# A change to a kernel

A Trainium2 kernel in raw Bass. Each change is traced through the code before it is run; then its result is given, and at the end why.

## The inputs

The reference program's inputs, by name, type and shape:

~~~text
L0_attn_x_bld: float32 [8, 512, 256]
L0_attn_Wq: float32 [256, 16, 64]
L0_attn_Wkv_down: float32 [256, 64]
L0_attn_Wk_up: float32 [64, 16, 64]
L0_attn_Wv_up: float32 [64, 16, 64]
L0_attn_Wout: float32 [16, 64, 256]
L0_ffn_gate_w: float32 [256, 16]
L0_ffn_gate_b: float32 [16]
L0_ffn_shared_wg: float32 [256, 128]
L0_ffn_shared_wu: float32 [256, 128]
L0_ffn_shared_wd: float32 [128, 256]
L0_ffn_experts_wg: float32 [16, 256, 128]
L0_ffn_experts_wu: float32 [16, 256, 128]
L0_ffn_experts_wd: float32 [16, 128, 256]
L1_attn_W_DQ: float32 [128, 16]
L1_attn_W_UQ: float32 [16, 128]
L1_attn_W_DKV: float32 [256, 16]
L1_attn_W_UKV: float32 [32, 256]
L1_attn_W_QR: float32 [64, 16]
L1_attn_W_KR: float32 [64, 16]
L1_attn_W_O: float32 [16, 16]
L1_attn_q_norm_w: float32 [16]
L1_attn_k_norm_w: float32 [16]
L1_ffn_W_fc: float32 [1024, 256]
L1_ffn_W_proj: float32 [256, 1024]
~~~

## The kernel

This version passes the check below. Parts that the changes do not touch are left out, as marked.

~~~python
from contextlib import ExitStack
import numpy as np
import concourse.bass as bass
from concourse import mybir
from concourse.alu_op_type import AluOpType as ALU
F32 = mybir.dt.float32
R32 = mybir.dt.float32r
U32 = mybir.dt.uint32
I32 = mybir.dt.int32
ACT = mybir.ActivationFunctionType
AX = mybir.AxisListType
P = 128
B, L, D = 8, 512, 256
KT = D // P
TT = L // P
NT = B * TT
H = 16
LD = 64
NPAIR = H // 2
E, I = 16, 128
NW = E + 1
HD = D // H
# ... lines 23 to 30 left out
QOFF = [P * i * (i + 1) // 2 for i in range(TT + 1)]
TRI = QOFF[TT]
SGROUP = [[0, 1], [2], [3]]
SCOL = [0, P, 0, 0]
# ... lines 35 to 38 left out
class Held:
    def __init__(self, nc, ctx, stage):
        self.nc, self.ctx, self.stage, self.sems = nc, ctx, stage, []
        ctx.callback(self.clear)
    def clear(self):
        self.nc.clear_and_free_semaphores(self.sems)
        self.nc.all_engine_barrier()
    def sb(self, name, shape, dt=F32):
        return self.ctx.enter_context(self.nc.sbuf_tensor(f"{self.stage}_{name}", shape, dt))
    def ps(self, name):
        return self.ctx.enter_context(self.nc.psum_tensor(f"{self.stage}_{name}", [P, 512], F32))
    def sem(self, name, from1=False):
        self.sems.append(self.nc.alloc_semaphore(f"{self.stage}_{name}" + ("_from1" if from1 else "")))
        return self.sems[-1]
def due(value):
    return not isinstance(value, int) or value > 0
BACK0 = 3
# ... lines 56 to 62 stand in the diff
        wvo = S.sb("wvo", [P, NPAIR, D])
        wdn2 = S.sb("wdn2", [P, KT, 2, LD])
# ... lines 65 to 167 stand in the diff
        kl = [S.sb(f"kl{j}", [P, L], R32) for j in range(2)]
        latv = [S.sb(f"latv{j}", [P, TT, LD]) for j in range(2)]
# ... lines 170 to 179 stand in the diff
            [S.sem(f"qdma{p}{c}") for c in range(2)] for p in range(2)]
        s_lat, s_v, s_q, s_y, s_out = S.sem("lat"), S.sem("v"), S.sem("q"), S.sem("y"), S.sem("out")
        s_kh, s_latv, s_qhi, s_yc = S.sem("kh"), S.sem("latv"), S.sem("qhi"), S.sem("yc")
# ... lines 183 to 188 left out
        def batch_at(n, step):
            b, left = divmod(n - step, H)
# ... lines 191 to 201 left out
        with nc.Block() as blk:
            @blk.sync
            def _(sp):
                def load_x(b):
                    sp.wait_ge(s_q, NPAIR * (b - 1))
                    if b >= 2:
                        sp.wait_ge(s_v, b - 1)
                    sp.dma_start(xT[b % 2][:], A["xT"][b:b + 1, :, :].rearrange("o (k p) t -> p (o k) t", p=P)
                                 ).then_inc(s_xT, 16)
                def load_tokens(b):
                    sp.dma_start(X[:, b * TT:(b + 1) * TT, :], A["x"][b:b + 1, :, :].rearrange("o (t p) d -> p (o t) d", p=P)
                                 ).then_inc(s_xtok, 16)
                def low_words(g):
                    for c in range(2):
                        sp.wait_ge(s_qlo, 2 * g + c + 1)
# ... lines 217 to 222 stand in the diff
                        low_words(pair_ahead(n))
                    if batch_at(n, LOAD_X) is not None and batch_at(n, LOAD_X) + 1 < B:
                        load_x(batch_at(n, LOAD_X) + 1)
                    if batch_at(n, LOAD_TOKENS) is not None:
# ... lines 227 to 234 stand in the diff
                        last = pe.matmul(ps_kv[:], wdn2[:, k, :, :], xT[b % 2][:, k, :],
                                         start=k == 0, stop=k == KT - 1)
                    last.then_inc(s_lat, 1)
# ... lines 238 to 243 stand in the diff
                        last = pe.matmul(ps_q[:], wqk[:, k, P * p:P * (p + 1)], xT[b % 2][:, k, :],
                                         start=k == 0, stop=k == KT - 1)
                    last.then_inc(s_q, 1)
                def scores(n):
                    b, g, c = n // H, n // 2, n % 2
                    pe.wait_ge(s_qhi, n + 1)
# ... lines 250 to 255 stand in the diff
                        for i in tiles:
                            keys = P * (i + 1)
                            to = ps_score[grp][:, SCOL[i]:SCOL[i] + keys]
                            q = qs[:, g % 2, c, P * i:P * (i + 1)]
                            pe.matmul(to, q, kh[b % 2][:, 0:keys], start=True, stop=False)
                            last = pe.matmul(to, q, kl[b % 2][:, 0:keys], start=False, stop=True)
# ... lines 262 to 267 stand in the diff
                                pe.wait_ge(s_pt_dve, n)
                        elif grp == 1:
                            if n >= 1:
# ... lines 271 to 273 left out
                        for k, i in [(k, i) for k in TGROUPS[grp] for i in range(k, TT)]:
                            col = TCOL[k] - TGCOL[grp] + P * (i - k)
                            last = pe.transpose(ps_trans[(3 * n + grp) % 2][:, col:col + P],
                                                prob[:, n % 4, QOFF[i] + P * k:QOFF[i] + P * (k + 1)], C.ident[:])
                        last.then_inc(s_trans, 1)
                def attend(g):
                    pe.wait_ge(s_pt_act, 2 * (2 * g + 2))
# ... lines 281 to 286 stand in the diff
                            at = TCOL[k]
                            last = pe.matmul(ps_y[LD * c:LD * (c + 1), P * k:L], latv[g // NPAIR % 2][:, k, :],
                                             probT[:, (2 * g + c) % 4, at:at + L - P * k],
                                             start=k == 0, stop=k == TT - 1)
                    last.then_inc(s_y, 1)
                def values(b):
                    pe.wait_ge(s_kl, b + 1)
                    for t in range(TT):
                        for k in range(KT):
                            last = pe.matmul(ps_kv[:, LD * t:LD * (t + 1)], xT[b % 2][:, k, P * t:P * (t + 1)],
                                             wdn2[:, k, 0, :], start=k == 0, stop=k == KT - 1)
                    last.then_inc(s_v, 1)
                def out(b, t):
                    if t == 0:
                        pe.wait_ge(s_yc, NPAIR * (b + 1))
# ... lines 302 to 310 left out
                        pe.wait_ge(s_max, TT * NHEAD0)
                    for p in range(NPAIR):
# ... lines 313 to 323 stand in the diff
                        latent(batch_at(n, START) + 1)
                    if pair_ahead(n) is not None:
# ... lines 326 to 334 left out
            @blk.scalar
            def _(act):
                def keys(b):
                    act.wait_ge(s_lat, b + 1)
                    if b >= 2:
                        act.wait_ge(s_score, 3 * H * (b - 1))
                    act.activation(kh[b % 2][:], ps_kv[:], ACT.Copy).then_inc(s_kh, 1)
                def q_high(g):
                    act.wait_ge(s_q, g + 1)
                    for c in range(2):
                        rows = slice(LD * c, LD * (c + 1))
                        act.activation(qs[rows, g % 2, c, :], ps_q[rows, :], ACT.Copy).then_inc(s_qhi, 1)
                def exps(n):
                    for i in range(TT):
                        act.wait_ge(s_max, TT * n + i + 1)
                        at = prob[:, n % 4, QOFF[i]:QOFF[i + 1]]
                        act.activation(at, at, ACT.Exp, scale=-1.0, bias=negmax[:, n % 4, i:i + 1],
                                       accum_out=rowsum[:, n % 4, i:i + 1]).then_inc(s_exp, 1)
                def copy_turned(n, grp):
                    act.wait_ge(s_trans, 3 * n + grp + 1)
                    act.activation(probT[:, n % 4, TGCOL[grp]:TGCOL[grp] + TGLEN[grp]],
                                   ps_trans[(3 * n + grp) % 2][:, 0:TGLEN[grp]], ACT.Copy).then_inc(s_pt_act, 1)
                def keep_values(b):
                    act.wait_ge(s_v, b + 1)
                    if b >= 2:
                        act.wait_ge(s_y, NPAIR * (b - 1))
                    act.activation(latv[b % 2][:], ps_kv[:, 0:TT * LD].rearrange("p (t c) -> p t c", t=TT),
                                   ACT.Copy).then_inc(s_latv, 1)
                def outputs(g):
                    act.wait_ge(s_y, g + 1)
# ... lines 365 to 372 stand in the diff
                    if 1 <= n <= NHEAD0:
                        exps(n - 1)
# ... lines 375 to 382 left out
                    if batch_at(n, KEEP_VALUES) is not None:
                        keep_values(batch_at(n, KEEP_VALUES))
            @blk.vector
            def _(dve):
                def keys(b):
                    dve.wait_ge(s_kh, b + 1)
                    if b >= 2:
                        dve.wait_ge(s_score, 3 * H * (b - 1))
                    dve.tensor_tensor(kl[b % 2][:], ps_kv[:], kh[b % 2][:].bitcast(F32), ALU.subtract
                                      ).then_inc(s_kl, 1)
                def q_low(g):
                    for c in range(2):
                        rows = slice(LD * c, LD * (c + 1))
# ... lines 396 to 398 left out
                def mask_max(n):
                    for grp, tiles in enumerate(SGROUP):
                        dve.wait_ge(s_score, n * 3 + grp + 1)
# ... lines 402 to 408 left out
                def copy_turned(n, grp):
                    dve.wait_ge(s_trans, 3 * n + grp + 1)
                    dve.tensor_copy(probT[:, n % 4, TGCOL[grp]:TGCOL[grp] + TGLEN[grp]],
                                    ps_trans[(3 * n + grp) % 2][:, 0:TGLEN[grp]]).then_inc(s_pt_dve, 1)
                def normalise(n):
# ... lines 414 to 416 left out
                    for i in range(TT):
                        at = prob[:, n % 4, QOFF[i]:QOFF[i + 1]]
                        dve.tensor_scalar(at, at, recip[:, n % 4, i:i + 1], None, ALU.mult).then_inc(s_norm, 1)
                def add(b, t):
# ... lines 421 to 425 left out
                    at = X[:, b * TT + t, :]
                    dve.tensor_tensor(at, out_bank(b, t)[:, 0:D], at, ALU.add).then_inc(s_sum, 1)
# ... lines 428 to 431 left out
                def write(b):
                    dve.wait_ge(s_rstd, b + 1)
                    for t in range(TT):
# ... lines 435 to 447 stand in the diff
                        normalise(n - 2)
                    if pair_ahead(n) is not None:
# ... lines 450 to 452 left out
                    if batch_at(n, WRITE) is not None and batch_at(n, WRITE) < B - 1:
                        write(batch_at(n, WRITE))
# ... lines 455 to 460 stand in the diff
                    pool.tensor_scalar(rstd[:], mv[:, :, 1], LN_EPS, None, ALU.add).then_inc(s_var, 1)
                    pool.wait_ge(s_var, b + 1)
                    pool.tensor_tensor(rstd[:], rstd[:], C.minus_half[:, 0:TT], ALU.pow).then_inc(s_rstd, 1)
NS = 80
SLOTS = NS * P
GT = 4
# ... lines 467 to 474 left out
class Features:
    def __init__(self, S, C, X):
        self.C, self.X = C, X
        self.tok = [S.sb(f"tok{j}", [P, GT, D]) for j in range(2)]
        self.xs = [S.sb(f"xs{j}", [P, KT, GL]) for j in range(2)]
        self.ps = [S.ps(f"ps_turn{k}") for k in range(KT)]
        self.s_tok, self.s_turn, self.s_xs = S.sem("tok"), S.sem("turn"), S.sem("xs")
        self.passed = S.sem("tok_pass")
    def fetch(self, pool, g, j):
# ... lines 484 to 487 left out
        pool.tensor_copy(self.tok[j][:], self.X[:, bass.ds(g * GT, GT), :]).then_inc(self.s_tok, 1)
# ... lines 489 to 497 left out
    def keep(self, act, g, j):
        for k in range(KT):
            act.wait_ge(self.s_turn, g * KT + k + 1)
            act.activation(self.xs[j][:, k, :], self.ps[k][:], ACT.Copy).then_inc(self.s_xs, 1)
class ExpertStore:
    def __init__(self, nc, ctx, C):
        S = Held(nc, ctx, "es")
# ... lines 505 to 509 left out
        self.before = S.sb("before", [P, P])
# ... lines 511 to 513 left out
        self.s_w, self.s_small = S.sem("w"), S.sem("small")
        self.rows = nc.dram_tensor("token_rows", (NT * P, D), F32).ap()
        self.Y = nc.dram_tensor("slot_out", (SLOTS, D), F32).ap()
    def part(self, pool, A, b):
        if b == 0:
            small = [(self.gate[:], A["gate_w"].rearrange("(k p) e -> p k e", p=P)),
                     (self.shared_gu[:, :, 0, :], A["swg"].rearrange("(k p) i -> p k i", p=P)),
                     (self.shared_gu[:, :, 1, :], A["swu"].rearrange("(k p) i -> p k i", p=P)),
                     (self.shared_d[:], A["swd"]), (self.bias[:], A["gate_b"]),
                     (self.iota[:], A["iota"]), (self.tiota[:], A["tiota"]),
                     (self.before[:], A["before"]), (self.thr[:], A["thr"]),
                     (self.cols[:], A["cols"]), (self.token[:], A["token"]),
                     (self.lower[:], A["lower"])]
            for dst, src in small:
                pool.dma_start(dst, src).then_inc(self.s_small, 16)
            self.small = 16 * len(small)
        wgu = self.wgu[:].rearrange("p e (k c i) -> p e k c i", k=KT, c=2)
        for e in range(b * E // B, (b + 1) * E // B):
            for c, src in enumerate(("ewg", "ewu")):
                pool.dma_start(wgu[:, e, :, c, :], A[src][e].rearrange("(k p) i -> p k i", p=P)
                               ).then_inc(self.s_w, 16)
            pool.dma_start(self.wd[:, e, :], A["ewd"][e]).then_inc(self.s_w, 16)
    def ready(self, eng):
        eng.wait_ge(self.s_w, 16 * 3 * E)
def route_and_share(nc, X, base, slot, weight, tile_expert, source, z, s_z, C, ES):
    with ExitStack() as ctx:
        S = Held(nc, ctx, "mr")
        bias, iota, tiota, before, thr, lower = (
            ES.bias, ES.iota, ES.tiota, ES.before, ES.thr, ES.lower)
# ... lines 543 to 554 left out
        tiles, first, after = S.sb("tiles", [P, E]), S.sb("first", [P, E]), S.sb("after", [P, E])
# ... lines 556 to 575 left out
        s_rows, s_within, s_row_hot, s_hit, s_tile_hot, s_inv, s_source = (
            S.sem(n) for n in ("rows", "within", "row_hot", "hit", "tile_hot", "inv", "source"))
# ... lines 578 to 599 left out
        with nc.Block() as blk:
            @blk.sync
            def _(sp):
                rows = ES.rows.rearrange("(t p) d -> p t d", p=P)
                for g in range(NG):
                    sp.dma_start(rows[:, tiles_of(g), :], X[:, tiles_of(g), :]).then_inc(s_rows, 16)
                sp.wait_ge(s_rows, 16 * NG)
            @blk.gpsimd
            def _(pool):
                for g in range(SHARED):
                    product(pool, g)
                pool.wait_ge(s_source, 1)
                pool.wait_ge(s_rows, 16 * NG)
                for n in range(NFIRST):
                    pool.indirect_dma_start(z[n][:], None, ES.rows,
                                            bass.IndirectOffsetOnAxis(source[:, n:n + 1], 0)
                                            ).then_inc(s_z[n], 16)
            @blk.tensor
            def _(pe):
                pe.wait_ge(ES.s_small, ES.small)
# ... lines 620 to 701 left out
            def _(act):
                def keep(g):
                    for k in range(KT):
                        act.wait_ge(s_turn, KT * g + k + 1)
                        act.activation(xs[:, k, g * GL:(g + 1) * GL], ps_turn[k][:], ACT.Copy).then_inc(s_xs, 1)
# ... lines 707 to 711 left out
                def parts(g):
# ... lines 713 to 718 left out
                    act.activation(lin[j][:], ps_u[j][:], ACT.Copy).then_inc(s_lin, 1)
                def results(g):
                    for c in range(2):
                        act.wait_ge(s_down, 2 * g + c + 1)
                        act.activation(base[:, g * GT + 2 * c:g * GT + 2 * c + 2, :],
                                       ps_d[c][:].rearrange("p (t d) -> p t d", d=D), ACT.Copy).then_inc(s_kept, 1)
# ... lines 725 to 731 left out
                def tiles_hot(g):
# ... lines 733 to 735 left out
                    for t in range(GT):
                        last = act.activation(tile_hot[g % NRING][:, 2 * t:2 * t + 2, :],
                                              hit[g % 2][:, 2 * t:2 * t + 2, :], ACT.Copy,
                                              scale=ES.token[:, g * GT + t:g * GT + t + 1])
# ... lines 740 to 750 left out
            def _(dve):
                done = [0]
                def do(ins):
                    done[0] += 1
                    ins.then_inc(s_v, 1)
# ... lines 756 to 792 left out
                dve.wait_ge(ES.s_small, ES.small)
# ... lines 794 to 839 left out
def experts(nc, X, base, tile_expert, source, z, s_z, C, ES):
    Y, wgu, wd = ES.Y, ES.wgu, ES.wd
    with ExitStack() as ctx:
        S = Held(nc, ctx, "m3")
# ... lines 844 to 849 left out
        ps_zT, ps_gu, ps_hT, ps_y = ([S.ps(f"{n}{r}") for r in range(2)]
# ... lines 851 to 856 left out
        with nc.Block() as blk:
            @blk.sync
            def _(sp):
                for m in range(NS):
                    sp.wait_ge(s_yc, m + 1)
                    sp.dma_start(Y[P * m:P * (m + 1), :], y[m % R][:]).then_inc(s_out[m % R], 16)
                for r in range(R):
                    sp.wait_ge(s_out[r], NS // R * 16)
            @blk.gpsimd
            def _(pool):
                for n in range(NFIRST, NS):
                    if n >= R:
                        pool.wait_ge(s_zT, n - R + 1)
                    pool.indirect_dma_start(z[n % R][:], None, ES.rows,
                                            bass.IndirectOffsetOnAxis(source[:, n:n + 1], 0)
                                            ).then_inc(s_z[n % R], 16)
            @blk.tensor
            def _(pe):
# ... lines 875 to 878 left out
                for n in range(NS + 3):
# ... lines 880 to 901 left out
                    if within(n, 2):
# ... lines 903 to 906 left out
                        pe.transpose(ps_hT[j][:, 0:P], hid[j][:], C.ident[:]).then_inc(s_hT, 1)
# ... lines 908 to 915 left out
            def _(act):
                for n in range(NS + 1):
                    r = n % R
                    if within(n):
                        j = r % 2
                        act.wait_ge(s_zT, n + 1)
                        if due(n - 1):
                            act.wait_ge(s_gu, n - 1)
                        act.activation(zT[j][:], ps_zT[j][:, 0:D].rearrange("p (k t) -> p k t", k=KT),
                                       ACT.Copy).then_inc(s_zTc, 1)
                    if within(n, 1):
                        m, j = n - 1, (r - 1) % 2
                        act.wait_ge(s_gu, m + 1)
                        if due(m - 1):
                            act.wait_ge(s_hid, m - 1)
                        act.activation(gact[j][:], ps_gu[j][:, 0:I], ACT.Silu).then_inc(s_silu, 1)
            @blk.vector
            def _(dve):
                for n in range(NS + 3):
                    r = n % R
                    if within(n, 1):
                        m, j = n - 1, (r - 1) % 2
                        dve.wait_ge(s_silu, m + 1)
                        if due(m - 1):
                            dve.wait_ge(s_hT, m - 1)
                        dve.tensor_tensor(hid[j][:], gact[j][:], ps_gu[j][:, I:2 * I], ALU.mult
                                          ).then_inc(s_hid, 1)
                    if within(n, 2):
                        m, j = n - 2, r % 2
                        dve.wait_ge(s_hT, m + 1)
                        if due(m - 1):
                            dve.wait_ge(s_y, m - 1)
                        dve.tensor_copy(hidT[j][:], ps_hT[j][:, 0:P]).then_inc(s_hTc, 1)
                    if within(n, 3):
                        m, j = n - 3, (r - 3) % 2
                        rm = (r - 3) % R
                        dve.wait_ge(s_y, m + 1)
                        if m >= R:
                            dve.wait_ge(s_out[rm], m // R * 16)
                        dve.tensor_copy(y[rm][:], ps_y[j][:, 0:D]).then_inc(s_yc, 1)
                    if n < 2 * SHARED:
                        at = X[:, 2 * n:2 * n + 2, :]
                        dve.scalar_tensor_tensor(at, at, 2.0, base[:, 2 * n:2 * n + 2, :], ALU.mult, ALU.add)
def layer0_experts(nc, X, slot, weight, ES, C):
    with ExitStack() as ctx:
        S = Held(nc, ctx, "m")
# ... lines 962 to 967 left out
HH = 8
SQ, SK, SV, SG = range(4)
HV = 32
QUAD = 4
# ... lines 972 to 988 left out
        for _ in range(steps):
# ... lines 990 to 1005 left out
class FeedForward:
    def __init__(self, S, X, C, A, wfc, wpj, xs, hid, pos, acc, ps_turn, ps_h, ps_y):
        self.X, self.C, self.A = X, C, A
        self.wfc, self.wpj, self.xs, self.hid, self.pos, self.acc = wfc, wpj, xs, hid, pos, acc
        self.ps_turn, self.ps_h, self.ps_y = ps_turn, ps_h, ps_y
# ... lines 1011 to 1018 left out
        for cols, sem in ((slice(0, 2 * P), self.s_wfc0), (slice(2 * P, FF), self.s_wfc)):
            sp.dma_start(self.wfc[:, :, cols], wfcT[:, :, cols]).then_inc(sem, 16)
        sp.dma_start(self.wpj, self.A["wpjT"].rearrange("(k p) d -> p k d", p=P)).then_inc(self.s_wpj, 16)
    def store(self, sp, m):
        out = self.A["out"].rearrange("b (t p) d -> p (b t) d", p=P)
        rows = slice(chunk_tiles(m)[0], tiles_until(m))
# ... lines 1025 to 1115 left out
def layer1(nc, X, folded, slot, weight, Y, C, A):
    bounce = nc.dram_tensor("bounce", (2, 4, P, L), F32).ap()
    with ExitStack() as ctx:
        S = Held(nc, ctx, "a1")
        w, qk_norm = folded
# ... lines 1121 to 1140 left out
        part = yq[:, 0:TT * QUAD * HD].rearrange("p (t j d) -> p t j d", t=TT, j=QUAD)
# ... lines 1142 to 1146 left out
        ps_score = [S.ps(f"ps_score{g}") for g in range(3)]
        ps_st = [S.ps(f"ps_st{g}") for g in range(2)]
        ps_a, ps_b, ps_y = S.ps("ps_a"), S.ps("ps_b"), S.ps("ps_y")
# ... lines 1150 to 1153 left out
        s_v, s_vc = S.sem("v"), S.sem("vc")
# ... lines 1155 to 1191 left out
        half = [probT[:].rearrange("p r t -> p (r t)")[:, QUAD * TRI * j:QUAD * TRI * (j + 1)] for j in range(2)]
        wide = lambda j, i: half[j][:, GL * i:GL * (i + 1)]
        FFN = FeedForward(
            S, X, C, A, wfc=v_all[:, 0:2].rearrange("p k t h d -> p k (t h d)"),
# ... lines 1196 to 1202 left out
        with nc.Block() as blk:
            @blk.sync
            def _(sp):
# ... lines 1206 to 1215 left out
                def fill(u):
# ... lines 1217 to 1225 left out
                    half = slice(QUAD * (u % 2), QUAD * (u % 2 + 1))
                    for c in range(4):
                        rows = slice(HD * c, HD * (c + 1))
# ... lines 1229 to 1249 left out
            def _(pool):
# ... lines 1251 to 1338 left out
            def _(pe):
# ... lines 1340 to 1360 left out
                def turn_queries(f):
# ... lines 1362 to 1364 left out
                    else:
                        pe.wait_ge(s_vc, f)
# ... lines 1367 to 1378 left out
                def rotation(f):
                    pe.wait_ge(s_kw, f + 1)
                    pe.matmul(ps_b[:], w[:, SG, :], xs[f % 2][:], start=True, stop=True).then_inc(s_g, 1)
# ... lines 1382 to 1400 left out
                def turn_max(u):
# ... lines 1402 to 1405 left out
                    pe.transpose(ps_st[item % 2][:, 0:P], negmax[u % 2][:], C.ident[:]).then_inc(s_st, 1)
# ... lines 1407 to 1421 left out
                def attend(u, blocks):
                    f = u // 2
                    if blocks[0] == 0:
                        pe.wait_ge(s_cut, 2 * QUAD * (u + 1))
                        pe.wait_ge(s_vc, f + 1)
# ... lines 1427 to 1465 left out
                for n in SLOTS_ALL:
# ... lines 1467 to 1474 left out
                    if n == TURN0:
                        pe.wait_ge(s_lo, 2 * NFRONT)
                        pe.wait_ge(s_vc, NFRONT)
# ... lines 1478 to 1528 left out
            def _(act):
                filler = C.mask[ONE:P, :].unsqueeze(1).to_broadcast([P - ONE, QUAD, L])
                def parts(i):
# ... lines 1532 to 1536 left out
                    act.activation(lin, ps_gu[i % 2][1][:], ACT.Copy).then_inc(s_lin, 1)
                for buf in QS:
                    act.activation(buf[ONE:P, :, :], filler, ACT.Copy, scale=0.0).then_inc(s_clear, 1)
                parts(0)
                for buf in KS[0:2]:
                    act.activation(buf[ONE:P, :, :], filler, ACT.Copy, scale=0.0, bias=1.0).then_inc(s_clear, 1)
                parts(1)
                for buf in KS[2:NQ]:
                    act.activation(buf[ONE:P, :, :], filler, ACT.Copy, scale=0.0, bias=1.0).then_inc(s_clear, 1)
                def features(f):
# ... lines 1547 to 1550 left out
                    act.activation(xs[f % 2][:], ps_a[:], ACT.Copy).then_inc(s_xs, 1)
                def keep(f, a):
# ... lines 1553 to 1557 left out
                    act.activation(raw(f, a)[:], ps_b[:], ACT.Copy).then_inc(s_rawc, 1)
                def square(f, a):
# ... lines 1560 to 1562 left out
                    act.activation(sq[:, a, :], raw(f, a)[:], ACT.Square, scale=(2 * HD) ** -0.5).then_inc(s_sq, 1)
                def keep_values(f):
                    act.wait_ge(s_v, f + 1)
                    if f >= NV:
                        act.wait_ge(s_y, 2 * (f - NV) + 2)
                    act.activation(V[f % NV][:, :, :, 0:HD],
                                   ps_a[:].rearrange("p (t h d) -> p t h d", t=TT, h=HH),
                                   ACT.Copy).then_inc(s_vc, 1)
                def high(f, a):
                    if f >= 1:
                        act.wait_ge((s_wk if a else s_wq)[(f - 1) % 2], 32 * ((f - 1) // 2 + 1))
                    if a:
                        act.wait_ge(s_fin, f + 1)
                        act.activation(words[2][:], fin, ACT.Copy).then_inc(s_hi, 1)
                    else:
                        act.wait_ge(s_bc, 2 * f + 1)
                        act.activation(words[0][:], ps_a[:], ACT.Copy, scale=qk_norm[:, 0:1]).then_inc(s_hi, 1)
                def weigh(f):
# ... lines 1581 to 1583 left out
                    act.activation(fin, ps_b[:], ACT.Copy, scale=qk_norm[:, 1:2]).then_inc(s_kw, 1)
                def keep_max(u):
# ... lines 1586 to 1589 left out
                    act.activation(shift[u % 2][:], ps_st[item % 2][0:QUAD * TT, 0:P], ACT.Copy).then_inc(s_stc, 1)
# ... lines 1591 to 1614 left out
                for n in SLOTS_ALL:
                    if n >= 12 and n % QUAD == 2 and (n - 14) // QUAD < NQUADS:
# ... lines 1617 to 1621 left out
                        act.activation(yq[:], ps_y[:], ACT.Copy).then_inc(s_yc, 1)
# ... lines 1623 to 1679 left out
            def _(dve):
                for buf in negmax:
                    dve.memset(buf[:], 0.0)
                def low(f, a):
# ... lines 1684 to 1688 left out
                    else:
                        dve.scalar_tensor_tensor(words[1][:], ps_a[:], qk_norm[:, 0:1], words[0][:].bitcast(F32),
                                                 ALU.mult, ALU.subtract).then_inc(s_lo, 1)
                def product(i):
# ... lines 1693 to 1696 left out
                    dve.tensor_tensor(hid[:], gact, lin, ALU.mult).then_inc(s_hid, 1)
                def add(i):
                    for c in range(2):
# ... lines 1700 to 1702 left out
                        dve.scalar_tensor_tensor(at, at, 2.0, ps_st[c][:].rearrange("p (t d) -> p t d", d=D),
                                                 ALU.mult, ALU.add).then_inc(s_share, 1)
                def mix(b, t):
# ... lines 1706 to 1708 left out
                    for c in range(2):
                        dve.scalar_tensor_tensor(at, got[n % NGATHER][:, c, :], weight[:, n, c:c + 1], at,
                                                 ALU.mult, ALU.add).then_inc(s_mix, 1)
# ... lines 1712 to 1728 left out
                def mask_max(n):
# ... lines 1730 to 1732 left out
                    for g, tiles in enumerate(SGROUP):
                        dve.wait_ge(s_score, n * 3 + g + 1)
                        for i in tiles:
# ... lines 1736 to 1743 left out
                            to = QOFF[max(i, 1)] - P if i else QOFF[2] - P
# ... lines 1745 to 1749 left out
                def outputs(u):
# ... lines 1751 to 1753 left out
                    dve.reciprocal(recip[:], y[:, :, :, HD]).then_inc(s_recip, 1)
                    dve.wait_ge(s_recip, u + 1)
                    dve.tensor_tensor(part, y[:, :, :, 0:HD],
                                      recip[:].unsqueeze(3).to_broadcast([P, TT, QUAD, HD]),
                                      ALU.mult).then_inc(s_part, 1)
                    dve.wait_ge(s_part, u + 1)
                    at = X[:, b * TT:(b + 1) * TT, cols].rearrange("p t (j d) -> p t j d", d=HD)
                    dve.tensor_tensor(at, at, part, ALU.add).then_inc(s_sum, 1)
                def statistics(b, t):
# ... lines 1763 to 1766 left out
                    dve.bn_stats(stats[:, t, :], X[:, b * TT + t, :]).then_inc(s_stat, 1)
# ... lines 1768 to 1808 left out
def build(nc, A):
    with ExitStack() as ctx:
        C = Held(nc, ctx, "c")
        X = C.sb("X", [P, NT, D])
        C.ident, C.mask = C.sb("ident", [P, P]), C.sb("mask", [P, L])
# ... lines 1814 to 1825 stand in the diff
def shape_constants():
    f32 = np.float32
    after = np.arange(P)[None, :] > np.arange(P)[:, None]
    mask = np.zeros((P, L), f32)
    mask[:, L - P:] = np.where(after, f32(MASKED), f32(0))
    heads = np.kron(np.eye(HH), np.ones((HD, HD))).astype(f32)
    rows = lambda a: np.ascontiguousarray(np.broadcast_to(np.asarray(a, f32), (P,) + np.shape(a)))
    return {
        "ident": np.eye(P, dtype=f32), "mask": mask, "before": after.astype(f32),
        "cols": rows(np.arange(P)), "token": np.add.outer(np.arange(P), P * np.arange(NT) - MIDDLE).astype(f32),
        "iota": rows(np.arange(E)), "tiota": rows(np.arange(NS)), "thr": rows(P * np.arange(NT)),
        "lower": rows(P * np.tril(np.ones((E, E)), -1)), "block": heads,
    }
# ... lines 1839 to 1848 stand in the diff
        "ewg": i[f0 + "experts_wg"], "ewu": i[f0 + "experts_wu"], "ewd": i[f0 + "experts_wd"],
        "wdq": eight(i[a1 + "W_DQ"]), "wuqT": eight(i[a1 + "W_UQ"].T),
        "wdkv": eight(i[a1 + "W_DKV"]), "wukT": eight(i[a1 + "W_UKV"][:HD].T),
        "wuvT": i[a1 + "W_UKV"][HD:].T, "wkr": eight(i[a1 + "W_KR"]), "wqr": eight(i[a1 + "W_QR"]),
        "woT": eight(i[a1 + "W_O"].T),
        "qk_norm": np.stack([np.tile(i[a1 + "q_norm_w"], HH), np.tile(i[a1 + "k_norm_w"], HH)], 1),
# ... lines 1855 to 1857 left out
def kernel(**inputs):
# ... lines 1859 to 1862 left out
    A = {k: nc.dram_tensor(f"in_{k}", v.shape, mybir.dt.from_np(v.dtype), kind="ExternalInput").ap()
         for k, v in arrays.items()}
    A["out"] = nc.dram_tensor("out", (B, L, D), F32, kind="ExternalOutput").ap()
# ... lines 1866 to 1868 left out
~~~

## The check

Each version is built for the chip and then run in the instruction-level simulator with its race detector on. The run must end, and the outputs must be finite and agree with the reference within bounds. A version can fail by a data race, a semaphore race, a deadlock, NaN or inf, wrong values, a read of memory that it has not written, or a refusal by the build. The simulator fills memory that was never written with NaN and refuses most reads of bytes that still belong to an earlier tile. The race detector takes semaphore waits and drains, with what follows from them, as order. Queue order serves between TensorE's matmuls and transposes, except in the row-tile case below; on another engine it does not order a compute instruction's write after an earlier compute instruction's read, whatever the distance. It also counts as data races, when nothing orders them, two engines on one PSUM bank and 32-partition quadrant, reads included; two matmuls from different row tiles of one tiling mode into one bank and quadrant; and two Pool instructions in which different Q7 cores both read or both write the same 16 partitions, the cores being counted from each operand's start partition. A wait on an engine's compute instruction covers its earlier compute instructions. Most reads of SBUF or PSUM bytes last written under another tensor's name are refused, padding included.

## Change 1, to the kernel above

~~~diff
--- before.py
+++ after.py
@@ -56,7 +56,7 @@
 NHEAD0 = B * H
 NPAIR0 = NHEAD0 // 2
 NY = 12
-def layer0_attention(nc, X, folded, C, A, s_const, meanwhile):
+def layer0_attention(nc, X, folded, C, A, meanwhile):
     with ExitStack() as ctx:
         S = Held(nc, ctx, "a0")
         wqk = S.sb("wqk", [P, KT, H * LD])
@@ -65,103 +65,18 @@
         xT = [S.sb(f"xT{j}", [P, KT, L]) for j in range(2)]
         s_xT = S.sem("xT")
         w, qk_norm = folded
-        with ExitStack() as pctx:
-            W = Held(nc, pctx, "a0w")
-            wqT = W.sb("wqT", [LD, H, D])
-            wkT = W.sb("wkT", [LD, H, LD])
-            wvT = W.sb("wvT", [LD, H, LD])
-            wo = W.sb("wo", [LD, H, D])
-            wdq, wuqT = W.sb("wdq", [P, P]), W.sb("wuqT", [P, P])
-            wdkv, wukT, wuvT = W.sb("wdkv", [P, 2, P]), W.sb("wukT", [P, 2, P]), W.sb("wuvT", [P, 2, HD])
-            wkr, wqr = W.sb("wkr", [64, P]), W.sb("wqr", [64, P])
-            woT, vc, block = W.sb("woT", [HD, P]), W.sb("vc", [HD, P]), W.sb("block", [P, P])
-            s_wqk, s_wvo, s_wdn, s_w1 = W.sem("wqk"), W.sem("wvo"), W.sem("wdn"), W.sem("w1")
-            s_qk, s_vo, s_cp, s_cv = W.sem("qk"), W.sem("vo"), W.sem("cp"), W.sem("cv")
-            s_p, s_c, s_vc = W.sem("p"), W.sem("c"), W.sem("vc")
-            pqk = [W.ps("pqk0"), W.ps("pqk1")]
-            pvo = [W.ps("pvo0"), W.ps("pvo1")]
-            ps = [W.ps(f"p1{i}") for i in range(4)]
-            with nc.Block() as blk:
-                @blk.sync
-                def _(sp):
-                    sp.dma_start(wqT[:], A["wqT"]).then_inc(s_wqk, 16)
-                    sp.dma_start(wkT[:], A["wkT"]).then_inc(s_wqk, 16)
-                    sp.dma_start(wvT[:], A["wvT"]).then_inc(s_wvo, 16)
-                    sp.dma_start(wo[:], A["wo"]).then_inc(s_wvo, 16)
-                    for c in range(2):
-                        sp.dma_start(wdn2[:, :, c, :], A["wdn"].rearrange("(k p) c -> p k c", p=P)
-                                     ).then_inc(s_wdn, 16)
-                    sp.dma_start(xT[0][:], A["xT"][0:1, :, :].rearrange("o (k p) t -> p (o k) t", p=P)
-                                 ).then_inc(s_xT, 16)
-                    sp.dma_start(C.ident[:], A["ident"]).then_inc(s_const, 16)
-                    sp.dma_start(C.mask[:], A["mask"]).then_inc(s_const, 16)
-                    sp.wait_ge(s_const, 32)
-                    sp.wait_ge(s_wdn, 32)
-                @blk.tensor
-                def _(pe):
-                    pe.wait_ge(s_wqk, 32)
-                    for k in range(KT):
-                        for half in range(2):
-                            n = 2 * k + half
-                            if n >= 2:
-                                pe.wait_ge(s_cp, n - 1)
-                            for h in range(8):
-                                hh = 8 * half + h
-                                ins = pe.matmul(pqk[n % 2][:, h * LD:(h + 1) * LD],
-                                                wqT[:, hh, k * P:(k + 1) * P], wkT[:, hh, :],
-                                                start=True, stop=True)
-                            ins.then_inc(s_qk, 1)
-                    pe.wait_ge(s_w1, 16 * 10)
-                    pe.matmul(ps[0][:, 0:P], wdq[:], wuqT[:], start=True, stop=True).then_inc(s_p, 1)
-                    for c in range(2):
-                        last = pe.matmul(ps[1][:, 0:P], wdkv[:, c, :], wukT[:, c, :], start=c == 0, stop=c == 1)
-                    last.then_inc(s_p, 1)
-                    pe.matmul(ps[2][:, 0:P], wkr[:], wqr[:], start=True, stop=True).then_inc(s_p, 1)
-                    for c in range(2):
-                        last = pe.matmul(ps[3][0:HD, 0:P], wuvT[:, c, :], wdkv[:, c, :], start=c == 0, stop=c == 1)
-                    last.then_inc(s_p, 1)
-                    pe.wait_ge(s_wvo, 32)
-                    for p in range(NPAIR):
-                        if p >= 2:
-                            pe.wait_ge(s_cv, p - 1)
-                        for c in range(2):
-                            ins = pe.matmul(pvo[p % 2][LD * c:LD * (c + 1), 0:D], wvT[:, 2 * p + c, :],
-                                            wo[:, 2 * p + c, :], start=True, stop=True)
-                        ins.then_inc(s_vo, 1)
-                    pe.wait_ge(s_vc, 1)
-                    pe.matmul(ps[0][:, 0:P], vc[:], woT[:], start=True, stop=True).then_inc(s_p, 1)
-                @blk.scalar
-                def _(act):
-                    loads = [(wdq[:], A["wdq"]), (wuqT[:], A["wuqT"]),
-                             (wdkv[:], A["wdkv"].rearrange("(c p) d -> p c d", p=P)),
-                             (wukT[:], A["wukT"].rearrange("(c p) d -> p c d", p=P)),
-                             (wuvT[:], A["wuvT"].rearrange("(c p) d -> p c d", p=P)),
-                             (wkr[:], A["wkr"]), (wqr[:], A["wqr"]), (woT[:], A["woT"]),
-                             (block[:], A["block"]), (qk_norm[:], A["qk_norm"])]
-                    for dst, src in loads:
-                        act.dma_start(dst, src).then_inc(s_w1, 16)
-                    for n in range(4):
-                        act.wait_ge(s_qk, n + 1)
-                        act.activation(wqk[:, n // 2, 512 * (n % 2):512 * (n % 2 + 1)], pqk[n % 2][:],
-                                       ACT.Copy, scale=LD ** -0.5).then_inc(s_cp, 1)
-                @blk.vector
-                def _(dve):
-                    dve.wait_ge(s_w1, 16 * 10)
-                    dve.tensor_scalar(qk_norm[:, 0:1], qk_norm[:, 0:1], HD ** -0.5, None, ALU.mult
-                                      ).then_inc(s_c, 1)
-                    for n, to in enumerate((SQ, SK, SG)):
-                        dve.wait_ge(s_p, n + 1)
-                        dve.tensor_tensor(w[:, to, :], ps[n][:, 0:P], block[:], ALU.mult).then_inc(s_c, 1)
-                    dve.wait_ge(s_p, 4)
-                    dve.tensor_copy(vc[:], ps[3][0:HD, 0:P]).then_inc(s_vc, 1)
-                    for p in range(NPAIR):
-                        dve.wait_ge(s_vo, p + 1)
-                        dve.tensor_copy(wvo[:, p, :], pvo[p % 2][:, 0:D]).then_inc(s_cv, 1)
-                    dve.wait_ge(s_p, 5)
-                    dve.tensor_tensor(w[:, SV, :], ps[0][:, 0:P], block[:], ALU.mult).then_inc(s_c, 1)
-                @blk.gpsimd
-                def _(pool):
-                    pool.memset(C.minus_half[:], -0.5)
+        wqT = C.probs[:, 0:2, :].rearrange("p r t -> p (r t)")[:, 0:NPAIR * D].rearrange("p (q d) -> p q d", d=D)
+        wkT = C.probs[:, 2, 0:NPAIR * LD].rearrange("p (q c) -> p q c", c=LD)
+        wdq, wuqT = S.sb("wdq", [P, P]), S.sb("wuqT", [P, P])
+        wdkv, wukT, wuvT = S.sb("wdkv", [P, 2, P]), S.sb("wukT", [P, 2, P]), S.sb("wuvT", [P, 2, HD])
+        wkr, wqr = S.sb("wkr", [64, P]), S.sb("wqr", [64, P])
+        woT, vc, block = S.sb("woT", [HD, P]), S.sb("vc", [HD, P]), S.sb("block", [P, P])
+        s_wkT, s_wvo, s_wdn, s_mask, s_ident, s_w1 = (
+            S.sem(n) for n in ("wkT", "wvo", "wdn", "mask", "ident", "w1"))
+        s_fold, s_wqk, s_vo, s_cv, s_small, s_c, s_vc, s_last = (
+            S.sem(n) for n in ("fold", "wqk", "vo", "cv", "small", "c", "vc", "last"))
+        s_wqT = [S.sem(f"wqT{f}") for f in range(2)]
+        FOLDS = NPAIR // 2
         prob, probT = C.probs[:, 0:4, :], C.probs[:, 4:8, :]
         negmax, rowsum, recip = (S.sb(n, [P, 4, TT]) for n in ("negmax", "rowsum", "recip"))
         kh = [S.sb(f"kh{j}", [P, L], R32) for j in range(2)]
@@ -170,10 +85,13 @@
         qs = S.sb("qs", [P, 2, 2, L], R32)
         qlow = S.sb("qlow", [P, 2, L], R32)
         yT = S.sb("yT", [P, NY, L])
+        wo = yT[:, 0:4, :].rearrange("p r t -> p (r t)").rearrange("p (q d) -> p q d", d=D)
+        wvT = yT[:, 4, :].rearrange("p (q c) -> p q c", c=LD)
         stats, mv, rstd = S.sb("stats", [P, TT, 6]), S.sb("mv", [P, TT, 2]), S.sb("rstd", [P, TT])
         ps_score = [S.ps(f"ps_score{g}") for g in range(3)]
         ps_trans = [S.ps(f"ps_trans{g}") for g in range(2)]
         ps_q, ps_y, ps_kv = S.ps("ps_q"), S.ps("ps_y"), S.ps("ps_kv")
+        ps_fold = [ps_trans, ps_score[0:2]]
         s_score, s_max, s_exp, s_recip, s_norm, s_trans, s_pt_act, s_pt_dve = (
             S.sem(n) for n in ("score", "max", "exp", "recip", "norm", "trans", "pt_act", "pt_dve"))
         s_xtok, s_qdma = S.sem("xtok"), [
@@ -217,6 +135,10 @@
                         rows, to = slice(LD * c, LD * (c + 1)), slice(LD * (1 - c), LD * (2 - c))
                         sp.dma_start(qs[to, g % 2, c, :].bitcast(F32),
                                      qlow[rows, g % 2, :].bitcast(F32)).then_inc(s_qdma[g % 2][c], 16)
+                sp.dma_start(wkT, A["wkT"]).then_inc(s_wkT, 16)
+                for f in range(2):
+                    pairs = slice(FOLDS * f, FOLDS * (f + 1))
+                    sp.dma_start(wqT[:, pairs, :], A["wqT"][:, pairs, :]).then_inc(s_wqT[f], 16)
                 low_words(0)
                 for n in SLOTS_ALL:
                     if pair_ahead(n) is not None:
@@ -227,8 +149,45 @@
                         load_tokens(batch_at(n, LOAD_TOKENS))
             @blk.tensor
             def _(pe):
+                def fold_queries(f):
+                    pe.wait_ge(s_wkT, 16)
+                    pe.wait_ge(s_wqT[f], 16)
+                    for q in range(FOLDS):
+                        for k in range(KT):
+                            for c in range(2):
+                                rows, to = slice(LD * c, LD * (c + 1)), LD * (FOLDS * k + q)
+                                last = pe.matmul(ps_fold[f][c][:, to:to + LD],
+                                                 wqT[rows, FOLDS * f + q, P * k:P * (k + 1)],
+                                                 wkT[rows, FOLDS * f + q, :], start=True, stop=True)
+                    last.then_inc(s_fold, 1)
+                def fold_second():
+                    pe.wait_ge(s_w1, 16 * 10)
+                    pe.matmul(ps_y[:, 0:P], wdq[:], wuqT[:], start=True, stop=True)
+                    for c in range(2):
+                        pe.matmul(ps_y[:, P:2 * P], wdkv[:, c, :], wukT[:, c, :], start=c == 0, stop=c == 1)
+                    pe.matmul(ps_y[:, 2 * P:3 * P], wkr[:], wqr[:], start=True, stop=True)
+                    for c in range(2):
+                        last = pe.matmul(ps_y[0:HD, 3 * P:4 * P], wuvT[:, c, :], wdkv[:, c, :],
+                                         start=c == 0, stop=c == 1)
+                    last.then_inc(s_small, 1)
+                def fold_last():
+                    pe.wait_ge(s_vc, 1)
+                    pe.wait_ge(s_c, 4)
+                    pe.matmul(ps_y[:, 0:P], vc[:], woT[:], start=True, stop=True).then_inc(s_last, 1)
+                def fold_values(i):
+                    pe.wait_ge(s_wvo, 32)
+                    if i >= 2:
+                        pe.wait_ge(s_cv, i - 1)
+                    for q in range(2):
+                        for c in range(2):
+                            rows = slice(LD * c, LD * (c + 1))
+                            last = pe.matmul(ps_trans[i % 2][rows, D * q:D * (q + 1)], wvT[rows, 2 * i + q, :],
+                                             wo[rows, 2 * i + q, :], start=True, stop=True)
+                    last.then_inc(s_vo, 1)
                 def latent(b):
                     pe.wait_ge(s_xT, 16 * (b + 1))
+                    if b == 0:
+                        pe.wait_ge(s_wdn, 32)
                     if b >= 2:
                         pe.wait_ge(s_sum, TT * (b - 1))
                     for k in range(KT):
@@ -238,6 +197,8 @@
                 def project(g):
                     b, p = divmod(g, NPAIR)
                     pe.wait_ge(s_xT, 16 * (b + 1))
+                    if g in (0, FOLDS):
+                        pe.wait_ge(s_wqk, 4 if g else 2)
                     if g >= 1:
                         pe.wait_ge(s_qlo, 2 * g)
                     for k in range(KT):
@@ -250,6 +211,8 @@
                     pe.wait_ge(s_qdma[g % 2][c], 16 * (g // 2 + 1))
                     if n % H == 0:
                         pe.wait_ge(s_kl, b + 1)
+                    if n == 0:
+                        pe.wait_ge(s_wqk, 4)
                     for grp, tiles in enumerate(SGROUP):
                         if n >= 1:
                             pe.wait_ge(s_max, TT * (n - 1) + tiles[-1] + 1)
@@ -262,6 +225,9 @@
                         last.then_inc(s_score, 1)
                 def transposes(n, groups):
                     for grp in groups:
+                        if n == 0 and grp == 0:
+                            pe.wait_ge(s_ident, 16)
+                            pe.wait_ge(s_cv, FOLDS)
                         if grp == 0:
                             pe.wait_ge(s_norm, TT * (n + 1))
                             if n >= 1:
@@ -281,6 +247,8 @@
                     pe.wait_ge(s_pt_dve, 2 * g + 2)
                     if g >= 1:
                         pe.wait_ge(s_yc, g)
+                    else:
+                        pe.wait_ge(s_c, 5)
                     pe.wait_ge(s_latv, g // NPAIR + 1)
                     for k in range(TT):
                         for c in range(2):
@@ -313,11 +281,21 @@
                         last = pe.matmul(out_bank(b, t)[:, 0:D], yT[:, (NPAIR * b + p) % NY, P * t:P * (t + 1)],
                                          wvo[:, p, :], start=p == 0, stop=p == NPAIR - 1)
                     last.then_inc(s_out, 1)
+                fold_queries(0)
                 latent(0)
                 project(0)
+                fold_queries(1)
+                fold_second()
                 for n in SLOTS_ALL:
                     if n < NHEAD0:
                         scores(n)
+                    if n == 0:
+                        fold_values(0)
+                        fold_values(1)
+                    if n == 1:
+                        fold_last()
+                        fold_values(2)
+                        fold_values(3)
                     if 0 <= n - BACK0 < NHEAD0:
                         transposes(n - BACK0, (0, 1))
                     if batch_at(n, START) is not None and batch_at(n, START) + 1 < B:
@@ -365,8 +343,25 @@
                     if g >= NY:
                         act.wait_ge(s_out, TT * ((g - NY) // NPAIR + 1))
                     act.activation(yT[:, g % NY, :], ps_y[:], ACT.Copy).then_inc(s_yc, 1)
+                def keep_folded(f):
+                    act.wait_ge(s_fold, f + 1)
+                    for c in range(2):
+                        act.activation(wqk[:].rearrange("p k (q c d) -> p k q c d", c=2, d=LD)
+                                       [:, :, FOLDS * f:FOLDS * (f + 1), c, :],
+                                       ps_fold[f][c][:].rearrange("p (k q d) -> p k q d", k=KT, d=LD),
+                                       ACT.Copy, scale=LD ** -0.5).then_inc(s_wqk, 1)
+                act.dma_start(xT[0][:], A["xT"][0:1, :, :].rearrange("o (k p) t -> p (o k) t", p=P)
+                              ).then_inc(s_xT, 16)
+                for c in range(2):
+                    act.dma_start(wdn2[:, :, c, :], A["wdn"].rearrange("(k p) c -> p k c", p=P)).then_inc(s_wdn, 16)
+                act.dma_start(C.mask[:], A["mask"]).then_inc(s_mask, 16)
+                act.dma_start(wvT, A["wvT"]).then_inc(s_wvo, 16)
+                act.dma_start(wo, A["wo"]).then_inc(s_wvo, 16)
+                act.dma_start(C.ident[:], A["ident"]).then_inc(s_ident, 16)
+                keep_folded(0)
                 keys(0)
                 q_high(0)
+                keep_folded(1)
                 for n in SLOTS_ALL:
                     if 0 <= n - BACK0 < NHEAD0:
                         copy_turned(n - BACK0, 0)
@@ -435,13 +430,38 @@
                         at = X[:, b * TT + t, :]
                         dve.tensor_scalar(at, at, mv[:, t, 0:1], rstd[:, t:t + 1], ALU.subtract, ALU.mult
                                           ).then_inc(s_x, 1)
+                def weights_second():
+                    dve.wait_ge(s_w1, 16 * 10)
+                    dve.tensor_scalar(qk_norm[:, 0:1], qk_norm[:, 0:1], HD ** -0.5, None, ALU.mult
+                                      ).then_inc(s_c, 1)
+                    dve.wait_ge(s_small, 1)
+                    for n, to in enumerate((SQ, SK, SG)):
+                        dve.tensor_tensor(w[:, to, :], ps_y[:, P * n:P * (n + 1)], block[:], ALU.mult
+                                          ).then_inc(s_c, 1)
+                    dve.tensor_copy(vc[:], ps_y[0:HD, 3 * P:4 * P]).then_inc(s_vc, 1)
+                def weights_last():
+                    dve.wait_ge(s_last, 1)
+                    dve.tensor_tensor(w[:, SV, :], ps_y[:, 0:P], block[:], ALU.mult).then_inc(s_c, 1)
+                def keep_values(i):
+                    dve.wait_ge(s_vo, i + 1)
+                    dve.tensor_copy(wvo[:, 2 * i:2 * i + 2, :],
+                                    ps_trans[i % 2][:].rearrange("p (q d) -> p q d", d=D)).then_inc(s_cv, 1)
                 keys(0)
                 q_low(0)
+                weights_second()
+                dve.wait_ge(s_mask, 16)
                 for n in SLOTS_ALL:
                     for b, t in out_tiles(n, ADD, LAST_ADD):
                         add(b, t)
                     if n < NHEAD0:
                         mask_max(n)
+                    if n == 0:
+                        keep_values(0)
+                        keep_values(1)
+                    if n == 1:
+                        weights_last()
+                        keep_values(2)
+                        keep_values(3)
                     if 0 <= n - BACK0 < NHEAD0:
                         copy_turned(n - BACK0, 1)
                     if 0 <= n - 2 < NHEAD0:
@@ -455,6 +475,16 @@
                 write(B - 1)
             @blk.gpsimd
             def _(pool):
+                pool.memset(C.minus_half[:], -0.5)
+                second = [(wdq[:], A["wdq"]), (wuqT[:], A["wuqT"]),
+                          (wdkv[:], A["wdkv"].rearrange("(c p) d -> p c d", p=P)),
+                          (wukT[:], A["wukT"].rearrange("(c p) d -> p c d", p=P)),
+                          (wuvT[:], A["wuvT"].rearrange("(c p) d -> p c d", p=P)),
+                          (wkr[:], A["wkr"]), (wqr[:], A["wqr"]), (woT[:], A["woT"]),
+                          (block[:], A["block"]), (qk_norm[:], A["qk_norm"])]
+                for dst, src in second:
+                    pool.dma_start(dst, src).then_inc(s_w1, 16)
+                pool.wait_ge(s_q, 2)
                 for b in range(B):
                     meanwhile(pool, b)
                     pool.wait_ge(s_mv, TT * (b + 1))
@@ -1814,12 +1844,11 @@
         C.probs = C.sb("probs", [P, 2 * QUAD, TRI])
         C.shared_gu, C.shared_d = C.sb("shared_gu", [P, KT, 2, I]), C.sb("shared_d", [I, D])
         C.minus_half = C.sb("minus_half", [P, TT])
-        s_const = C.sem("const")
         slot, weight = C.sb("slot", [P, NT, 2], U32), C.sb("weight", [P, NT, 2])
         folded = C.sb("w", [P, 4, P]), C.sb("qk_norm", [P, 2])
         with ExitStack() as ectx:
             ES = ExpertStore(nc, ectx, C)
-            layer0_attention(nc, X, folded, C, A, s_const, lambda pool, b: ES.part(pool, A, b))
+            layer0_attention(nc, X, folded, C, A, lambda pool, b: ES.part(pool, A, b))
             layer0_experts(nc, X, slot, weight, ES, C)
             Y = ES.Y
         layer1(nc, X, folded, slot, weight, Y, C, A)
@@ -1839,10 +1868,11 @@
 def laid_out(i):
     a0, f0, a1, f1 = "L0_attn_", "L0_ffn_", "L1_attn_", "L1_ffn_"
     eight = lambda a: np.tile(a, (1, HH))
+    in_pairs = lambda a: a.reshape(LD, NPAIR, 2, -1).transpose(2, 0, 1, 3).reshape(2 * LD, NPAIR, -1)
     out = {
         "x": i[a0 + "x_bld"], "xT": i[a0 + "x_bld"].transpose(0, 2, 1),
-        "wqT": i[a0 + "Wq"].transpose(2, 1, 0), "wkT": i[a0 + "Wk_up"].transpose(2, 1, 0),
-        "wvT": i[a0 + "Wv_up"].transpose(2, 1, 0), "wo": i[a0 + "Wout"].transpose(1, 0, 2),
+        "wqT": in_pairs(i[a0 + "Wq"].transpose(2, 1, 0)), "wkT": in_pairs(i[a0 + "Wk_up"].transpose(2, 1, 0)),
+        "wvT": in_pairs(i[a0 + "Wv_up"].transpose(2, 1, 0)), "wo": in_pairs(i[a0 + "Wout"].transpose(1, 0, 2)),
         "wdn": i[a0 + "Wkv_down"],
         "gate_w": i[f0 + "gate_w"], "gate_b": i[f0 + "gate_b"].reshape(E, 1),
         "swg": i[f0 + "shared_wg"], "swu": i[f0 + "shared_wu"], "swd": i[f0 + "shared_wd"],
~~~

### Trace

1. Hunks in order.
 - Signature: `s_const` dropped.
 - Setup block: the separate `a0w` block, with its barrier, is removed. `wqT`, `wkT` become views of `C.probs`; ten small tensors and new semaphores join `a0`.
 - `wo`, `wvT` become views of `yT`; `ps_fold = [ps_trans, ps_score[0:2]]`.
 - SP: three weight loads ahead of `low_words(0)`.
 - PE: `fold_queries`, `fold_second`, `fold_last`, `fold_values`, with new waits in `latent`, `project`, `scores`, `transposes`, `attend`.
 - ACT: `keep_folded`, plus loads of `xT[0]`, `wdn2`, mask, `wvT`, `wo`, ident.
 - DVE: `weights_second`, `weights_last`, `keep_values`, a mask wait.
 - Pool: memset, ten loads, `wait_ge(s_q, 2)`.
 - Build: `C` holds no semaphore of its own. `laid_out`: `in_pairs`.

2. Waits lost with the old block: `s_const` 32, `s_wdn` 32, `s_wqk`, `s_wvo`, `s_w1`, and the closing barrier that covered `wqk`, `wvo`, `w`, `minus_half`, ident and mask. Each needs a successor. `wdn2`: `latent(0)` waits `s_wdn` 32. Mask: DVE waits `s_mask` 16 before its loop. Ident: `transposes(0)` waits `s_ident` 16. The others follow below.

3. Do the values still match? `in_pairs` turns [64,16,n] into [128,8,n], with row 64c+d, pair q, head 2q+c. `fold_queries` uses rows 64c..64c+63 and pair 4f+q, writing columns 64(4k+q) of `ps_fold[f][c]`; the last column is 64·7+64 = 512. `keep_folded` reads (k q d) and writes `wqk` viewed as (q c d) at pairs 4f..4f+3 and head c, so head 2q+c lands at column 128q+64c, which is where `project` reads it. For values, pair 2i+q with rows c goes to PSUM partitions 64c and columns 256q, then to `wvo[:, 2i+q, :]`. The layout agrees.

4. Do row tiles collide in PSUM? `fold_queries` alternates row tiles 0 and 64, each output spanning 128 partitions, but c selects the bank: `ps_trans[0]`/`[1]` for f=0 and `ps_score[0]`/`[1]` for f=1. In `fold_values` both row tiles share a bank, but write partitions 0–63 and 64–127, different quadrants. The Trainium skill's PSUM page says different quadrants of one bank may be accessed together. Every group has `start=True`, and nothing accumulates across another group's clear; a `first_mm` clears bits, not data, so the first 256 columns survive the second start.

5. Bank reuse of `ps_trans`: ACT reads both banks in `keep_folded(0)`, raising `s_wqk` to 2. `scores(0)` waits `s_wqk` 4 before `fold_values(0)` on the same queue, so both ACT reads are over. `fold_values(2)` waits `s_cv` 1 and `fold_values(3)` waits 2. `transposes(0)` waits `s_cv` 4. ACT's `ps_score` reads end before `scores(0)` by the same wait of 4. These bank handovers are ordered.

6. `ps_y`: `fold_second` fills four 128-column regions and the last matmul raises `s_small`. DVE raises `s_c` to 1 for `qk_norm`, to 4 for SQ, SK, SG, then `s_vc`. `fold_last` waits on `s_vc` 1 and `s_c` 4 before rewriting columns 0–127. `weights_last` makes `s_c` 5, and `attend(0)` waits 5 before its writes. No PE write can meet a DVE read there.

7. Aliases. `wqT` needs 8·256 = 2048 of 2·1280 floats and `wkT` needs 512 of 1280. `mask_max(0)` overwrites `prob[:, 0]`. Could PE still be reading `wqT`? `mask_max(0)` waits `s_score` 1, raised by PE after `fold_queries(1)`, so all fold reads are done. `yT` rows 0–4 hold `wo` and `wvT`; `outputs(0)` waits `s_y` 1, from an `attend(0)` whose `s_c` 5 can only come after `fold_last` in n=1. It must still follow `fold_values(3)`: `attend(0)` waits for `s_pt_act`, hence `transposes(0)`, at n=3 on PE. Reads and writes go under the same tensor names throughout.

8. `wvo` readers: `out` follows `transposes(0)`, which waited `s_cv` 4. `wqk`: `project(0)` waits 2, covering pairs 0–3, and `project(4)` waits 4. Both folds are covered.

9. `minus_half`: Pool memsets it and later reads it in `pow` with no direct wait between. Is that read ordered? `pool.wait_ge(s_var, b + 1)` waits on a Pool compute instruction queued after the memset, and a wait on a compute instruction covers its engine's earlier compute instructions. The read is ordered.

10. `s_xT`: ACT gives the first 16, SP's `load_x(1)` the next. Could the second fill the first wait? SP passes `low_words(0)`, needing `s_qlo` 2, which needs `project(0)`, which has passed `s_xT` 16. The two loads are never in flight together. `s_w1` 160, `s_wvo` 32 and `s_wdn` 32 are waited at full totals, and `s_wqT` is one semaphore per load.

11. Deadlock. PE: fold 0, latent, project 0 (needs ACT's `keep_folded(0)`, first in ACT's compute), fold 1, `fold_second` (Pool issues its loads before its `s_q` wait), `scores(0)`. ACT reaches `keep_folded(1)` after `q_high(0)`, which needs only `project(0)`. DVE's `weights_second` needs `s_small`, already queued on PE before scores. At n=0 DVE's `keep_values(0)` and `(1)` need `s_vo` 1 and 2, issued right after `scores(0)`. At n=1 `mask_max(1)` needs `scores(1)`, ahead of `fold_last`; then `s_last`, then `s_vo` 3 and 4, whose `s_cv` 1 and 2 exist already. Pool's `s_q` 2 comes from `project(1)`, which needs nothing from Pool beyond `s_w1`. No cycle.

12. Space, in bytes per partition. C: 32768+512+2048+40960+2048+1024+16+256+256+2048+8 = 81944. ES, with shapes inferred from its loads: 32768+16384+128+4+64+320+512+128+512+128+1024 = 51972. `a0` as before: `wqk` 8192, `wvo` 8192, `wdn2` 1024, `xT` 8192, `kh` 4096, `kl` 4096, `latv` 2048, `qs` 8192, `qlow` 4096, `yT` 24576, small ones 336 = 73040. Added: 512·8+1024·2 would count one too many 512s; the list is `wdq`, `wuqT`, `wkr`, `wqr`, `woT`, `vc`, `block` = 3584, plus 2048 and 128 = 5760.

13. Total 81944+51972+73040+5760 = 212716, against about 212,800: about 100 bytes left. Rounding `minus_half`, `qk_norm`, bias and `rstd` up to 32 bytes would add 84 and still fit. Some ES allocation lines are left out, so this margin is not proved, but no printed line exceeds it. PSUM is exactly eight banks.

14. Operand legality: `keep_folded` writes three free dims beside partitions; DVE products take one PSUM input; Pool touches no PSUM. `C.clear` now passes an empty semaphore list; its handling is not shown.

15. No printed line gives a fault. The riskiest new access is the reuse of `ps_trans` and `ps_score` for folding, closed by `pe.wait_ge(s_wqk, 4)` in `scores(0)`. The residual risk is a refusal for space, with about 100 bytes spare. The forecast is a pass.

Verdict before the run: it passes the check (chance of passing: 72 in 100).

### Result

The version passed the check. It also gave the right result on a Trainium2 chip.

## Why change 1 passed

A near version failed with a semaphore race:

~~~text
SemaphoreRace: PE (I-343) waits for semaphore $104 a0_wqT >= 16, which can be met by SP (I-53) (incremented it to 16) and also by SP (I-54) (incremented it to 32): on hardware the wait may pass after either.
~~~

From that version to this one:

~~~diff
--- before.py
+++ after.py
@@ -72,8 +72,9 @@
         wkr, wqr = S.sb("wkr", [64, P]), S.sb("wqr", [64, P])
         woT, vc, block = S.sb("woT", [HD, P]), S.sb("vc", [HD, P]), S.sb("block", [P, P])
-        s_wkT, s_wqT, s_wvo, s_wdn, s_mask, s_ident, s_w1 = (
-            S.sem(n) for n in ("wkT", "wqT", "wvo", "wdn", "mask", "ident", "w1"))
+        s_wkT, s_wvo, s_wdn, s_mask, s_ident, s_w1 = (
+            S.sem(n) for n in ("wkT", "wvo", "wdn", "mask", "ident", "w1"))
         s_fold, s_wqk, s_vo, s_cv, s_small, s_c, s_vc, s_last = (
             S.sem(n) for n in ("fold", "wqk", "vo", "cv", "small", "c", "vc", "last"))
+        s_wqT = [S.sem(f"wqT{f}") for f in range(2)]
         FOLDS = NPAIR // 2
         prob, probT = C.probs[:, 0:4, :], C.probs[:, 4:8, :]
@@ -138,5 +139,5 @@
                 for f in range(2):
                     pairs = slice(FOLDS * f, FOLDS * (f + 1))
-                    sp.dma_start(wqT[:, pairs, :], A["wqT"][:, pairs, :]).then_inc(s_wqT, 16)
+                    sp.dma_start(wqT[:, pairs, :], A["wqT"][:, pairs, :]).then_inc(s_wqT[f], 16)
                 low_words(0)
                 for n in SLOTS_ALL:
@@ -151,5 +152,5 @@
                 def fold_queries(f):
                     pe.wait_ge(s_wkT, 16)
-                    pe.wait_ge(s_wqT, 16 * (f + 1))
+                    pe.wait_ge(s_wqT[f], 16)
                     for q in range(FOLDS):
                         for k in range(KT):
~~~

The place that could most easily have broken is the split load of `wqT`. SP issues both halves back to back with nothing waiting between them, and `fold_queries(0)` must start on the first half alone. The lines that keep it right are `.then_inc(s_wqT[f], 16)` and `pe.wait_ge(s_wqT[f], 16)`: each semaphore has one load, so 16 means that half has landed.

The near version used one `s_wqT` and waited for `16 * (f + 1)`. Its message names PE (I-343) waiting for `a0_wqT >= 16`, met by SP (I-53) or by SP (I-54); these are, likely, the loads of f=0 and f=1, as only those two loads raise `a0_wqT`. The rule is in the message and in the Trainium skill's DMA page: two DMAs in flight on one semaphore can fill a count before the earlier one has fully landed. There the second load's partial increments could release PE onto a first half still arriving.

Other shared semaphores (`s_w1`, `s_wvo`, `s_wdn`) are waited for only at their full totals, which all their loads must supply. `s_xT` is shared too, but SP passes `low_words(0)` before `load_x(1)`, by which time PE has passed the wait for 16.

The trace in hindsight. The deciding step was 10, in one clause: "`s_wqT` is one semaphore per load". It did not say that the shared form would race, and step 15 ranked the reuse of the `ps_trans` and `ps_score` banks as riskier. Steps 12 and 13 inferred expert-store sizes from its loads; recounted, 212716 bytes against about 212,800 leaves about 100. Step 7's write in `mask_max` and step 10's link from `s_qlo` to `project(0)` rest on left-out lines. The result settles the doubts of steps 13 and 14: the build found space and accepted the empty semaphore list.

To carry over. When one load is split into several DMAs so that an engine can start on the first part, check that each part waited for separately has its own semaphore; a shared one is sound at the full total, or when the next load is issued only after the earlier wait has passed or after the loads that it counted have completed.
